# A change to a kernel

A Trainium2 kernel in raw Bass. Each change is traced through the code before it is run; then its result is given, and at the end why.

## The inputs

From the reference program:

~~~python
kernel_name = 'mk_gps_d2_gnn_r8_f89f3c'
~~~

The reference program's inputs, by name, type and shape:

~~~text
x: float32 [1250, 512]
src: int32 [21250]
dst: int32 [21250]
edge_weight: float32 [21250]
L0_gnn_Wp0: float32 [512, 512]
L0_gnn_bp0: float32 [512]
L0_gnn_Wl0: float32 [512, 512]
L0_gnn_bl0: float32 [512]
L0_gnn_Wr0: float32 [512, 512]
L0_gnn_g0: float32 [512]
L0_gnn_be0: float32 [512]
L0_gnn_Wp1: float32 [512, 512]
L0_gnn_bp1: float32 [512]
L0_gnn_Wl1: float32 [512, 512]
L0_gnn_bl1: float32 [512]
L0_gnn_Wr1: float32 [512, 512]
L0_gnn_g1: float32 [512]
L0_gnn_be1: float32 [512]
L0_gnn_Wp2: float32 [512, 512]
L0_gnn_bp2: float32 [512]
L0_gnn_Wl2: float32 [512, 512]
L0_gnn_bl2: float32 [512]
L0_gnn_Wr2: float32 [512, 512]
L0_mix_Wq: float32 [512, 512]
L0_mix_bq: float32 [512]
L0_mix_Wk: float32 [512, 512]
L0_mix_bk: float32 [512]
L0_mix_Wv: float32 [512, 512]
L0_mix_bv: float32 [512]
L0_mix_Wo: float32 [512, 512]
L0_mix_bo: float32 [512]
L0_mix_W1: float32 [512, 256]
L0_mix_b1: float32 [256]
L0_mix_W2: float32 [256, 512]
L0_mix_b2: float32 [512]
L0_mix_g1: float32 [512]
L0_mix_be1: float32 [512]
L0_mix_g2: float32 [512]
L0_mix_be2: float32 [512]
L0_ffn_Wg: float32 [512, 8]
L0_ffn_W1: float32 [8, 512, 256]
L0_ffn_b1: float32 [8, 256]
L0_ffn_W2: float32 [8, 256, 512]
L0_ffn_b2: float32 [8, 512]
L1_gnn_Wm: float32 [512, 256]
L1_gnn_bm: float32 [256]
L1_gnn_W1: float32 [512, 128]
L1_gnn_b1: float32 [128]
L1_gnn_gamma: float32 [128]
L1_gnn_beta: float32 [128]
L1_gnn_W2: float32 [128, 512]
L1_gnn_b2: float32 [512]
L1_mix_W_qkv: float32 [1536, 512]
L1_mix_W_proj: float32 [512, 512]
L1_mix_b_proj: float32 [512]
L1_ffn_Wr_sp: float32 [512, 8]
L1_ffn_br_sp: float32 [8]
L1_ffn_Wr_fq: float32 [512, 8]
L1_ffn_br_fq: float32 [8]
L1_ffn_Ws1: float32 [512, 256]
L1_ffn_bs1: float32 [256]
L1_ffn_Ws2: float32 [256, 512]
L1_ffn_bs2: float32 [512]
L1_ffn_W1_sp: float32 [8, 512, 256]
L1_ffn_b1_sp: float32 [8, 256]
L1_ffn_W2_sp: float32 [8, 256, 512]
L1_ffn_b2_sp: float32 [8, 512]
L1_ffn_W1_fq: float32 [8, 512, 256]
L1_ffn_b1_fq: float32 [8, 256]
L1_ffn_W2_fq: float32 [8, 256, 512]
L1_ffn_b2_fq: float32 [8, 512]
~~~

## The kernel

This version passes the check below. Parts that the changes do not touch are left out, as marked.

~~~python
from contextlib import ExitStack
import numpy as np
import concourse.bass as bass
from concourse import mybir
ALU = mybir.AluOpType
ACT = mybir.ActivationFunctionType
F32 = mybir.dt.float32
F32R = mybir.dt.float32r
BF16 = mybir.dt.bfloat16
I32 = mybir.dt.int32
I16 = mybir.dt.int16
X_AXIS = mybir.AxisListType.X
N = 1250
D = 512
TP = 125
NT = N // TP
KC = D // 128
# ... lines 18 to 73 left out
DENSE = ([("turn", t) for t in range(4)] + [("q", i) for i in range(2)] + [("turn", t) for t in range(4, 8)]
         + [("q", i) for i in range(2, 5)] + [("turn", t) for t in range(8, NT)] + [("q", i) for i in range(5, 12)]
         + all_of("k", NT) + all_of("v", NT) + [("kv", 0), ("ks", 0)])
DJ = {name: j for j, name in enumerate(DENSE)}
DENSE_BANK = [4 + i % 4 if kind == "turn" else i % 4 if kind == "q" else 7 for kind, i in DENSE]
# ... lines 79 to 82 left out
MORE = 1
LEAST = VIS + MORE
# ... lines 85 to 123 left out
def program(nc, A, out):
    ctx = ExitStack()
    with ctx:
# ... lines 127 to 158 left out
        V = sb("V", [128, 4, 512])
        rows = sb("rows", [128, NROW, D])
        home_bc = -(-nc.sbuf_base // 32) * 32
        BC = sb("BC", [128, 2, N + 2])[:, :, 0:N]
# ... lines 163 to 211 left out
        s80 = [sm(80) for _ in range(5)]
# ... lines 213 to 233 left out
        pick = nc.alloc_sbuf_tensor_at("pick", [128, NT, 24], F32R, offset=home_small + 4 * LG0, align_bytes=16)
        heavy_idx = mtop[0:TP, 0:NT].bitcast(I32)
        x_late = [at(AT_Q, (NT - 1) * D)[0:TP, :].rearrange("p (t d) -> p t d", d=D)[:, t, :] for t in range(NT - 1)]
        x_late += [V[0:TP, 3, :]]
        mu = mv[0:TP, :].rearrange("p (t two) -> p t two", two=2)[:, :, 0]
        var = mv[0:TP, :].rearrange("p (t two) -> p t two", two=2)[:, :, 1]
        logits_T = BC[0:8, 0, :]
        heavy_raw = BC[0:16, 0, 0:N // 2].bitcast(I16)
        heavy_top = nc.alloc_sbuf_tensor_at("heavy_top", [128, N], F32R, offset=home_bc, align_bytes=16)
        heavy_c = nc.alloc_sbuf_tensor_at("heavy_c", [128, N], F32R, offset=home_bc + 4 * (N + 2), align_bytes=16)
        tri0 = BC[0:TP, 1, 400:400 + TP]
        lgs2 = V[:, 2, 0:128]
        b2f = V[:, 3, :]
        MfA = A3[0:TP, :].rearrange("p (t d) -> p t d", t=NT)
        MfB = R1[0:TP, 0:NT * 256].rearrange("p (t d) -> p t d", t=NT)
        hg = A3[0:TP, 0:NT * 128].rearrange("p (t d) -> p t d", t=NT)
        flat = rows[:, :, :].rearrange("p s d -> p (s d)")
        xrow = [flat[:, D + D * i:D + D * i + D] for i in range(4)]
        iota128 = rows[0:TP, 2, 0:ST]
        xsT = [V[:, i, :].rearrange("p (k e) -> p k e", k=KC) for i in range(2)]
        hs = [wraw[:, FF * i:FF * i + FF] for i in range(2)]
        hT = [wraw[:, 2 * FF + FF * i:3 * FF + FF * i].rearrange("p (k e) -> p k e", k=2) for i in range(2)]
        ysb = [wraw[:, 4 * FF:4 * FF + D], wraw[:, 4 * FF + D:4 * FF + 2 * D], V[:, 3, :]]
        b1e = V[0:E, 2, :]
        b2e = rows[0:E1 + 1, 0, :]
        _bc = [0]
        def bc(k):
            a = BC[:, 0, _bc[0]:_bc[0] + k]
            _bc[0] += k
            return a
        tri = bc(TP)[0:TP, :]
        k128 = bc(NT)
        t8 = bc(E * E).rearrange("p (e f) -> p e f", e=E)
        i17 = bc(NS)
        pcol = bc(1)
        ntile = bc(E1)
        stile = bc(E1)
        etile = bc(E1)
        cnt16 = bc(E1)
        nk = bc(E1 * NT).rearrange("p (g k) -> p g k", k=NT)
        pp = bc(E1 * E).rearrange("p (g e f) -> p g e f", g=2, e=E)
        cmpE = bc(2 * NS * E).rearrange("p (g i e) -> p g i e", g=2, i=NS)
        exf = bc(2 * NS)
        exi = bc(2 * NS).bitcast(I32)
        ohx = bc(2 * NS)
        slotf = bc(2 * NT)
        sloti = bc(2 * NT).bitcast(I32)
        wk = bc(160)
        backi = bc(2 * NS).bitcast(I32)
        mgate = bc(2 * NS)
        itok = bc(NT)
        assert _bc[0] <= N
        _pk = [AT_R1 + 1384]
        def pk(k):
            a = arena[0:TP, _pk[0]:_pk[0] + k]
            _pk[0] += k
            return a
        oh_place = pk(2 * NT * ST).rearrange("p (g t e) -> p g t e", g=2, t=NT)
        tile_picks = pk(2 * NT * 2 * NS).rearrange("p (g t e) -> p g t e", g=2, t=NT)
        oh_tile = pk(2 * NT * NS).rearrange("p (g t e) -> p g t e", g=2, t=NT)
        tile_f, place_f = pk(2 * NT), pk(2 * NT)
        tile_i = pk(2 * NT).bitcast(I32)
        assert _pk[0] <= AT_R2
        blkQ = small[:, LG0:LG0 + 160].rearrange("p (c m) -> p c m", c=KC)
        blkK = small[:, LG0 + 160:LG0 + 320].rearrange("p (c m) -> p c m", c=KC)
        spread = [V[:, i, 0:KC * WIDE].rearrange("p (c m) -> p c m", c=KC) for i in range(2)]
        head_of = [HL[0:WIDE, 0, 512 * i:512 * i + 512].rearrange("p (c e) -> p c e", c=KC) for i in range(2)]
        shift = mtop[0:40, 16:19]
        esum = mtop[32:40, 0:3]
        etot = mtop[32:40, 3:4]
        slab_home = [at(AT_Q, NT * 500), A1[:, 0:NT * 500], A2[:, 0:NT * 500]]
        def slab_of(i):
            return slab_home[i][0:TP, :].rearrange("p (t e) -> p t e", t=NT)
        wst = [R1[0:TP, NT * 128 * i:NT * 128 * (i + 1)].rearrange("p (t e) -> p t e", t=NT) for i in range(2)]
        wtst = [R1[:, NT * 128 * (2 + i):NT * 128 * (2 + i) + N] for i in range(2)]
        _g = [AT_XX]
        def gr(k, p=128):
            a = arena[0:p, _g[0]:_g[0] + k]
            _g[0] += k
            return a
# ... lines 314 to 323 stand in the diff
        exw = gr(NCH, TP)
        hbf = [gr(NCH // 2, TP).bitcast(BF16) for _ in range(3)]
        assert _g[0] <= AT_ZERO
        dstf = V[0:TP, 1, 176:176 + NCH]
        ew = BC[0:TP, 0, 0:NCH]
        srcf = BC[0:TP, 0, 176:176 + NCH]
        blkf = BC[0:TP, 0, 352:352 + NCH]
        blki = BC[0:TP, 0, 528:528 + NCH].bitcast(I32)
        iota_d = BC[:, 0, 704:704 + BW]
        iota_b = BC[:, 0, 736:736 + NB]
        iota_c = BC[:, 0, 776:780]
        smw = BC[:, 0, 780:784]
        mm2 = BC[:, 0, 784:788]
        bnd_a = BC[:, 0, 800:800 + 2 * NB].rearrange("p (i b) -> p i b", i=2)
        bnd_b = BC[:, 0, 880:880 + 2 * NB].rearrange("p (i b) -> p i b", i=2)
        bnd_v = BC[:, 1, 0:4 * NB].rearrange("p (i b two) -> p i b two", i=2, two=2)
        bnd_c = BC[:, 1, 160:161]
        bnd_f = BC[0:1, 1, 164:164 + 2 * NB].rearrange("p (b two) -> p b two", two=2)
        bnd_i = BC[0:1, 1, 246:246 + 2 * NB].bitcast(I32)
# ... lines 343 to 349 stand in the diff
        ew_top = sem("ew_top")
        ew_spread = sem("ew_spread")
        dst_loaded = sem("dst_loaded")
        src_loaded = sem("src_loaded")
        ew_loaded = sem("ew_loaded")
        ew_max = sem("ew_max")
        cnt_copied = sem("cnt_copied")
        w_reduced = sem("w_reduced")
        xn_stored = sem("xn_stored")
        xn_loaded = sem("xn_loaded")
        wt_stored = [sem(f"wt_stored{i}") for i in range(2)]
        dve_seq = sem("dve_seq")
        pool_seq = sem("pool_seq")
        consts_ready = sem("consts_ready")
        w_loaded = sem("w_loaded")
        w_ready = sem("w_ready")
        w_used = sem("w_used")
        rows_loaded = sem("rows_loaded")
        x_in = [sem(f"x_in{i}") for i in range(2)]
        x_var = sem("x_var")
        x_std = sem("x_std")
        x_scaled = sem("x_scaled")
        x_normed = sem("x_normed")
        x_high = sem("x_high")
        wgl_ready = sem("wgl_ready")
        cols_loaded = sem("cols_loaded")
        exp_done = sem("exp_done")
        dn_full = sem("dn_full")
        dn_free = sem("dn_free")
        e_relu = sem("e_relu")
        e_exp = sem("e_exp")
        staged = sem("staged")
        staged_out = [sem(f"staged_out{i}") for i in range(2)]
        kv_loaded = sem("kv_loaded")
        ktot_added = sem("ktot_added")
        base_summed = sem("base_summed")
        at_full = sem("at_full")
        at_eps = sem("at_eps")
        at_rows = sem("at_rows")
        at_turned = sem("at_turned")
        at_high = sem("at_high")
        at_low = sem("at_low")
        counts_topped = sem("counts_topped")
        out_stored = sem("out_stored")
        oh_ready = sem("oh_ready")
        oh_used = sem("oh_used")
        more_ready = sem("more_ready")
        more_used = sem("more_used")
        bounds_ready = sem("bounds_ready")
        pre_ready = sem("pre_ready")
        blk_full = sem("blk_full")
        turn_full = sem("turn_full")
        turn_free = sem("turn_free")
        wst_stored = [sem(f"wst_stored{i}") for i in range(2)]
        h_low_ready = sem("h_low_ready")
        h_high_ready = sem("h_high_ready")
        heavy_idx_ready = sem("heavy_idx_ready")
        heavy_scattered = sem("heavy_scattered")
        heavy_loaded = sem("heavy_loaded")
        heavy_ready = sem("heavy_ready")
        counts_rounded = sem("counts_rounded")
        row_in = [sem(f"row_in{i}") for i in range(NROW)]
        row_turn = {name: [r for r in STREAM_ROWS if ROW_SLOT[r] == ROW_SLOT[name]].index(name) + 1 for name in STREAM_ROWS}
        var_ready = sem("var_ready")
        std_ready = sem("std_ready")
        shift_scale_ready = sem("shift_scale_ready")
        normed_rows = sem("normed_rows")
        cols_high = sem("cols_high")
        hidden_high = sem("hidden_high")
        hidden_low = sem("hidden_low")
        agg_high = sem("agg_high")
        agg_low = sem("agg_low")
        relu_ready = sem("relu_ready")
        acc_ready = sem("acc_ready")
        acc_stored = [sem(f"acc_stored{g}") for g in range(3)]
        acc_loaded = sem("acc_loaded")
        x_loaded = sem("x_loaded")
        base_loaded = sem("base_loaded")
        b2_loaded = sem("b2_loaded")
        twos_ready = sem("twos_ready")
# ... lines 430 to 1185 left out
        def stream_dve(dve, n, own, settle, row, heads, per_head):
            def stats(src, t):
                own(dve.bn_stats(bnst[0:TP, 6 * t:6 * t + 6], src))
            def spreads(g):
# ... lines 1190 to 1194 left out
                dve.sem_inc(var_ready, 1)
                own(dve.tensor_scalar(u10[0:TP, t0:t1], var[:, t0:t1], LN_EPS, None, ALU.add))
            def scales(site, g):
# ... lines 1198 to 1208 left out
                if site in SHIFTED:
                    own(dve.scalar_tensor_tensor(nbias[0:TP, t0:t1], mu[:, t0:t1], -1.0, r, ALU.mult, ALU.mult))
                    settle()
                    dve.sem_inc(shift_scale_ready, 1)
# ... lines 1213 to 1472 left out
            dve.sem_inc(top_ready, 1)
# ... lines 1474 to 1527 left out
            def shift_out(i):
# ... lines 1529 to 1531 left out
                dve.sem_inc(shift_ready, 1)
# ... lines 1533 to 1553 left out
            dve.sem_inc(heads_spread, 1)
# ... lines 1555 to 1603 left out
            dve.sem_inc(kvb_ready, 1)
# ... lines 1605 to 1749 left out
            dve.sem_inc(onehot_ready, 1)
# ... lines 1751 to 1796 left out
            for g in range(2):
# ... lines 1798 to 1800 left out
                dve.sem_inc(picks_ready, 1)
# ... lines 1802 to 1813 left out
            dve.sem_inc(tile_experts, 1)
            def add_shared(t):
                o = mx_wait(dve, ("sd", t))
                dve.tensor_tensor(R2t[:, t, :], o[0:TP, :], R2t[:, t, :], ALU.add).then_inc(mx_sem(("sd", t)), 1)
                mx_evacuated(dve, ("sd", t))
                dve.sem_inc(base_ready, 1)
            rows_normed(dve, 7, NT)
            for g in range(2):
                add_shared(2 * g)
                add_shared(2 * g + 1)
                o = mx_wait(dve, ("inv", g))
                dve.tensor_scalar(backi[:, NS * g:NS * g + NS], o[:, 0:NS], -1.0, float(N), ALU.mult, ALU.add)\
                    .then_inc(back_ready, 1)
                dve.tensor_copy(mgate[:, NS * g:NS * g + NS], o[:, NS:2 * NS]).then_inc(mx_sem(("inv", g)), 1)
            for t in range(4, NT):
                add_shared(t)
        def load_bounds(eng, regs, g):
            eng.reg_load(regs, bnd_i[0:1, 8 * g:8 * g + 8])
            return [(eng.snap(regs[2 * i], min_val=0, max_val=NCH - LEAST), eng.snap(regs[2 * i + 1], min_val=LEAST, max_val=NCH))
                    for i in range(4)]
        def graph_pe(pe, n, unit, unit_done, v4):
            pe.wait_ge(ew_max, 1)
            pe.transpose(ps[0:1, 6, 0:TP], smw[0:TP, 0:1], ident[0:TP, 0:TP]).then_inc(ew_turned, 1)
            pe.wait_ge(bounds_ready, 1)
            pe.transpose(ps[0:128, 0, 0:TP], dstf[:, 0:128], ident[0:TP, 0:TP])
            pe.transpose(ps[0:NCH - 128, 1, 0:TP], dstf[:, 128:NCH], ident[0:TP, 0:TP]).then_inc(turn_full, 1)
            pe.wait_ge(ew_top, 1)
            pe.matmul(ps[0:TP, 7, 0:2], lhsT=ones2[0:1, 0:1].to_broadcast([1, TP]), rhs=smw[0:1, 2:4], start=True, stop=True,
                      skip_group_check=True).then_inc(ew_spread, 1)
            pe.wait_ge(bounds_ready, 2)
            pe.transpose(ps[0:2 * NB, 2, 0:128], bnd_v[:, 0, :, :].rearrange("p b two -> p (b two)"), ident[:, :])
            pe.transpose(ps[0:2 * NB, 2, 128:NCH],
                         bnd_v[0:NCH - 128, 1, :, :].rearrange("p b two -> p (b two)"),
                         ident[0:NCH - 128, 0:NCH - 128]).then_inc(turn_full, 1)
            pe.wait_ge(bounds_ready, 3)
            pe.transpose(ps[0:1, 3, 0:2 * NB], bnd_c[0:2 * NB, 0:1], ident[0:2 * NB, 0:2 * NB]).then_inc(turn_full, 1)
            def dense_bank(name):
                j = DJ[name]
                b = DENSE_BANK[j]
                if b in DENSE_BANK[:j]:
                    pe.wait_ge(dn_free, j - DENSE_BANK[:j][::-1].index(b))
                return ps[:, b, :]
            def dense_rows(name, t, Hw, Lw):
                o = dense_bank(name)[0:TP, :]
                s = slice(TP * t, TP * t + TP)
                for k in range(KC):
                    pe.matmul(o, lhsT=X0H[:, k, s], rhs=Hw[:, k, :], start=k == 0, stop=False, skip_group_check=True)
                    pe.matmul(o, lhsT=X0H[:, k, s], rhs=Lw[:, k, :], start=False, stop=False, skip_group_check=True)
                    last = pe.matmul(o, lhsT=X0L[:, k, s], rhs=Hw[:, k, :], start=False, stop=k == KC - 1,
                                     skip_group_check=True)
                last.then_inc(dn_full, 1)
            def dense_cols(i, Hw, Lw):
                c0, w = CH[i // KC]
                f = slice(128 * (i % KC), 128 * (i % KC) + 128)
                o = dense_bank(("q", i))[:, 0:w]
                for k in range(KC):
                    pe.matmul(o, lhsT=Hw[:, k, f], rhs=X0H[:, k, c0:c0 + w], start=k == 0, stop=False,
                              skip_group_check=True)
                    pe.matmul(o, lhsT=Lw[:, k, f], rhs=X0H[:, k, c0:c0 + w], start=False, stop=False,
                              skip_group_check=True)
                    last = pe.matmul(o, lhsT=Hw[:, k, f], rhs=X0L[:, k, c0:c0 + w], start=False, stop=k == KC - 1,
                                     skip_group_check=True)
                last.then_inc(dn_full, 1)
            def turn_x(t):
                pe.wait_ge(x_normed, t + 1)
                o = dense_bank(("turn", t))
                for k in range(KC):
                    last = pe.transpose(o[:, TP * k:TP * k + TP], R1t[:, t, 128 * k:128 * k + 128], ident[0:TP, 0:TP])
                last.then_inc(dn_full, 1)
            for t in range(4):
                turn_x(t)
            weights = [v4(w) for w in unit()]
            pe.wait_ge(bounds_ready, 4)
            for name in DENSE[4:NT + 12]:
                if name[0] == "turn":
                    turn_x(name[1])
                else:
                    pe.wait_ge(dn_free, DJ[("turn", GROUPS[name[1] // KC][-1])] + 1)
                    dense_cols(name[1], *weights)
            unit_done()
            pe.wait_ge(pre_ready, 1)
# ... lines 1895 to 1900 stand in the diff
                if b == 6:
                    pe.wait_ge(turn_free, q)
                elif i == 2:
                    pe.wait_ge(turn_free, q - 1)
                for t in range(4 * i, min(4 * i + 4, NT)):
                    last = pe.transpose(ps[:, b, TP * (t - 4 * i):TP * (t - 4 * i) + TP], wst[g % 2][:, t, :],
                                        ident[0:TP, 0:TP])
                last.then_inc(turn_full, 1)
            def kv_part(t):
                pe.wait_ge(kv_loaded, 32 * (t + 1))
                if t == 0:
                    pe.wait_ge(dn_free, DJ[("v", NT - 1)] + 1)
                for c in range(KC):
                    f = slice(128 * c, 128 * c + 128)
                    last = pe.matmul(ps[:, 7, f], lhsT=K0t[:, t, f], rhs=R2t[:, t, f], start=t == 0 and c == 0,
                                     stop=t == NT - 1, skip_group_check=True)
                if t == NT - 1:
                    last.then_inc(dn_full, 1)
            def key_sums():
                pe.wait_ge(dn_free, DJ[("kv", 0)] + 1)
                pe.wait_ge(ktot_added, NT)
                for c in range(KC):
                    last = pe.matmul(ps[:, 7, 2 * c:2 * c + 2], lhsT=ktot[:, 128 * c:128 * c + 128], rhs=ones2[0:TP, :],
                                     start=True, stop=True, skip_group_check=True)
                last.then_inc(dn_full, 1)
            for b in range(NB):
                if b % 4 == 0:
                    bounds = load_bounds(pe, regs, b // 4)
                lo, hi = bounds[b % 4]
                if b < 2:
                    pe.wait_ge(dn_free, DJ[("q", (10, 11)[b])] + 1)
                else:
                    pe.wait_ge(w_reduced, b - 1)
                def visit(buffer, c, start):
                    for t in range(NT):
                        last = pe.matmul(ps[:, 3 * (b % 2) + t // 4, 128 * (t % 4):128 * (t % 4) + 128],
                                         lhsT=buffer[:, 128 * t:128 * t + 128], rhs=pre_flat[:, bass.ds(c * 128, 128)],
                                         start=(start and t % 4 == 0), stop=False, skip_group_check=True)
                    return last
                for i in range(VIS):
                    pe.wait_ge(oh_ready, VIS * b + i + 1)
                    visit(oh[i], lo + i, i == 0).then_inc(oh_used, 1)
# ... lines 1943 to 1950 stand in the diff
                    if kind == "kv":
                        kv_part(t)
                    elif kind == "ks":
                        key_sums()
                    else:
                        if t == 0:
                            weights = [v4(w) for w in unit()]
                        dense_rows((kind, t), t, *weights)
                        if t == NT - 1:
                            unit_done()
                if b >= 5 and b % 4:
                    turn_part((b - 5) // 4, (b - 5) % 4, 6)
            def attend(t):
                b = (6, 0)[t % 2]
                if t == 0:
                    pe.wait_ge(dn_free, len(DENSE))
                    pe.wait_ge(turn_free, 3 * (NG - 1))
                elif t == 1:
                    pe.wait_ge(w_reduced, NB - 1)
                else:
                    pe.wait_ge(at_rows, t - 1)
                for c in range(KC):
                    last = pe.matmul(ps[0:TP, b + c // 2, 130 * (c % 2):130 * (c % 2) + 130],
                                     lhsT=q_part(c)[:, TP * t:TP * t + TP], rhs=kvx[:, c, :, :].rearrange("p h e -> p (h e)"),
                                     start=True, stop=True, skip_group_check=True)
                last.then_inc(at_full, 1)
            def turn_rows(t):
                pe.wait_ge(at_rows, t + 1)
                if t >= 2:
                    pe.wait_ge(at_low, t - 1)
                elif t == 1:
                    pe.wait_ge(w_reduced, NB)
                for k in range(KC):
                    last = pe.transpose(ps[:, 2 + t % 2, TP * k:TP * k + TP], K0t[:, t, 128 * k:128 * k + 128],
                                        ident[0:TP, 0:TP])
                last.then_inc(at_turned, 1)
            attend(0)
            attend(1)
            for t in range(NT):
                turn_rows(t)
                if t + 2 < NT:
                    attend(t + 2)
            for i in range(3):
                turn_part(NG - 1, i, LAST_TURN[i])
        def graph_dve(dve, n, own, settle, row):
            def bounds_to_registers():
                dve.wait_ge(turn_full, 3)
                at_row = ps[0:1, 3, 0:2 * NB].rearrange("p (b two) -> p b two", two=2)
                dve.tensor_scalar(bnd_f[:, :, 0], at_row[:, :, 0], -1.0, float(NCH), ALU.mult, ALU.add).then_inc(dve_seq, 1)
                n.seq += 1
                dve.wait_ge(dve_seq, n.seq)
                dve.tensor_scalar(bnd_f[:, :, 0], bnd_f[:, :, 0], float(NCH - LEAST), None, ALU.min).then_inc(dve_seq, 1)
                n.seq += 1
                dve.wait_ge(dve_seq, n.seq)
                dve.tensor_scalar(bnd_f[:, :, 1], bnd_f[:, :, 0], float(LEAST), None, ALU.add).then_inc(dve_seq, 1)
                n.seq += 1
                dve.wait_ge(dve_seq, n.seq)
                dve.tensor_tensor(bnd_f[:, :, 1], bnd_f[:, :, 1], at_row[:, :, 1], ALU.max).then_inc(dve_seq, 1)
                n.seq += 1
                dve.wait_ge(dve_seq, n.seq)
                dve.tensor_copy(bnd_i, bnd_f.rearrange("p b two -> p (b two)")).then_inc(bounds_ready, 1)
            def q_out(i):
                c0, w = CH[i // KC]
                dve.wait_ge(e_exp, i + 1)
                dve.scalar_tensor_tensor(q_part(i % KC)[:, c0:c0 + w], ps[:, DENSE_BANK[DJ[("q", i)]], 0:w],
                                         bq_more[:, i % KC:i % KC + 1], V[:, i % 4, 0:w], ALU.add, ALU.max)\
                    .then_inc(dn_free, 1)
            def dense_row(kind, t):
                j = t if kind == "k" else NT + t
                dve.wait_ge(dn_full, DJ[(kind, t)] + 1)
                row_ready(dve, "b" + kind)
                if j >= 2:
                    dve.wait_ge(staged_out[j % 2], 16 * (j // 2))
                else:
                    dve.wait_ge(e_exp, 12)
                    dve.wait_ge(dn_free, DJ[("q", 11)] + 1)
                dve.tensor_tensor(V[0:TP, 2 * (j % 2), :], ps[0:TP, 7, :], row("b" + kind), ALU.add).then_inc(dn_free, 1)
                if kind == "v":
                    dve.wait_ge(dn_free, DJ[(kind, t)] + 1)
                    dve.sem_inc(staged, 1)
            def key_out(t):
                dve.wait_ge(e_exp, 12 + t + 1)
                v = V[0:TP, 2 * (t % 2), :]
                dve.scalar_tensor_tensor(v, v, 1.0, V[0:TP, 2 * (t % 2) + 1, :], ALU.add, ALU.max).then_inc(staged, 1)
            def kv_out():
                dve.wait_ge(dn_full, DJ[("kv", 0)] + 1)
                dve.tensor_tensor(kvx[:, :, :, 0:64], ps[:, 7, :].rearrange("p (c h e) -> p c h e", c=KC, h=2),
                                  mask_p[:, :].rearrange("p (h e) -> p h e", h=2).unsqueeze(1).to_broadcast([128, KC, 2, 64]),
                                  ALU.mult).then_inc(dn_free, 1)
            def key_sums_out():
                dve.wait_ge(dn_full, DJ[("ks", 0)] + 1)
                dve.tensor_tensor(kvx[:, :, :, 64:65].rearrange("p c h o -> p c (h o)"),
                                  ps[:, 7, 0:2 * KC].rearrange("p (c two) -> p c two", two=2),
                                  mask_p[:, :].rearrange("p (h e) -> p h e", h=2)[:, :, 0].unsqueeze(1)
                                  .to_broadcast([128, KC, 2]), ALU.mult).then_inc(dn_free, 1)
            sraw, draw = V[0:TP, 0, 0:NCH].bitcast(I32), V[0:TP, 1, 0:NCH].bitcast(I32)
            sizes = (128, NCH - 128)
            dve.wait_ge(ew_loaded, 16)
            dve.tensor_reduce(smw[0:TP, 0:1], ew, X_AXIS, ALU.max).then_inc(ew_max, 1)
            dve.wait_ge(dst_loaded, 16)
            dve.tensor_copy(dstf, draw).then_inc(bounds_ready, 1)
            own(dve.tensor_scalar(blki, draw, 5, None, ALU.logical_shift_right))
            dve.wait_ge(src_loaded, 16)
            own(dve.tensor_copy(srcf, sraw))
# ... lines 2055 to 2061 stand in the diff
            settle()
            dve.wait_ge(consts_ready, CONSTS)
            dve.wait_ge(ew_turned, 1)
            own(dve.tensor_reduce(smw[0:1, 1:2], ps[0:1, 6, 0:TP], X_AXIS, ALU.max))
            settle()
            dve.tensor_scalar(smw[0:1, 2:4], smw[0:1, 1:2].to_broadcast([1, 2]), 0.0, -1.0, ALU.max, ALU.mult)\
                .then_inc(ew_top, 1)
            dve.wait_ge(turn_full, 1)
            for h, k in enumerate(sizes):
                own(dve.tensor_reduce(mm2[0:k, 2 * h:2 * h + 1], ps[0:k, h, 0:TP], X_AXIS, ALU.min))
                own(dve.tensor_reduce(mm2[0:k, 2 * h + 1:2 * h + 2], ps[0:k, h, 0:TP], X_AXIS, ALU.max))
            settle()
            for h, k in enumerate(sizes):
                own(dve.tensor_scalar(bnd_a[0:k, h, :], iota_b[0:k, :], mm2[0:k, 2 * h + 1:2 * h + 2], None, ALU.is_le))
                own(dve.tensor_scalar(bnd_b[0:k, h, :], iota_b[0:k, :], float(BW - 1), mm2[0:k, 2 * h:2 * h + 1],
                                      ALU.add, ALU.is_ge))
            settle()
            for h, k in enumerate(sizes):
                own(dve.tensor_tensor(bnd_a[0:k, h, :], bnd_a[0:k, h, :], bnd_b[0:k, h, :], ALU.mult))
            settle()
            for h, k in enumerate(sizes):
                for w in range(2):
                    own(dve.tensor_scalar(bnd_v[0:k, h, :, w], bnd_a[0:k, h, :], iota_c[0:k, 2 * h + w:2 * h + w + 1], None,
                                          ALU.mult))
            settle()
            dve.sem_inc(bounds_ready, 1)
            own(dve.tensor_tensor(pre[:, 0:NCH, 0, :], iota_d[0:TP, :].unsqueeze(1).to_broadcast([TP, NCH, BW]),
                                  dlow.unsqueeze(2).to_broadcast([TP, NCH, BW]), ALU.is_equal))
            dve.wait_ge(turn_full, 2)
            dve.tensor_reduce(bnd_c[0:2 * NB, 0:1], ps[0:2 * NB, 2, 0:NCH], X_AXIS, ALU.max).then_inc(bounds_ready, 1)
            for t in range(NT):
                if t % 5 == 0:
                    dve.wait_ge(x_in[t // 5], 16)
                own(dve.bn_stats(bnst[0:TP, 6 * t:6 * t + 6], R1t[:, t, :]))
            settle()
            for t in range(NT):
                own(dve.bn_aggr(mv[0:TP, 2 * t:2 * t + 2], bnst[0:TP, 6 * t:6 * t + 6]))
            settle()
            dve.sem_inc(x_var, 1)
            own(dve.tensor_scalar(u10[0:TP, :], var, LN_EPS, None, ALU.add))
            bounds_to_registers()
            dve.wait_ge(x_std, 1)
            own(dve.reciprocal(rstd[0:TP, :], std[0:TP, :]))
            settle()
            own(dve.tensor_tensor(t10[0:TP, :], rstd[0:TP, :], rstd[0:TP, :], ALU.mult))
            settle()
            own(dve.scalar_tensor_tensor(t10[0:TP, :], u10[0:TP, :], -0.5, t10[0:TP, :], ALU.mult, ALU.mult))
            settle()
            own(dve.scalar_tensor_tensor(rstd[0:TP, :], t10[0:TP, :], 1.5, rstd[0:TP, :], ALU.add, ALU.mult))
            settle()
            own(dve.scalar_tensor_tensor(nbias[0:TP, :], mu, -1.0, rstd[0:TP, :], ALU.mult, ALU.mult))
            settle()
            dve.sem_inc(x_scaled, 1)
            def turn_low(t):
                s = slice(TP * t, TP * t + TP)
                dve.wait_ge(x_high, t + 1)
                dve.tensor_tensor(X0L[:, :, s], ps[:, DENSE_BANK[DJ[("turn", t)]], 0:TP * KC]
                                  .rearrange("p (k e) -> p k e", k=KC), X0H[:, :, s].bitcast(F32), ALU.subtract)\
                    .then_inc(dn_free, 1)
            def weighted_part(i):
                own(dve.tensor_copy(hbf[i], exw))
                settle()
                if i < 2:
                    own(dve.tensor_tensor(exw, exw, hbf[i], ALU.subtract))
                own(dve.tensor_tensor(pre[:, 0:NCH, 1 + i, :], pre[:, 0:NCH, 0, :],
                                      hbf[i].unsqueeze(2).to_broadcast([TP, NCH, BW]), ALU.mult))
                settle()
            dve.wait_ge(exp_done, 2)
            weighted_part(0)
            dve.wait_ge(cols_loaded, 32)
            own(dve.tensor_scalar(bq_less, cols[:, COLS["bq"]:COLS["bq"] + 4], -1.0, None, ALU.mult))
            own(dve.tensor_scalar(bq_more, cols[:, COLS["bq"]:COLS["bq"] + 4], 1.0, None, ALU.add))
            settle()
            dve.wait_ge(exp_done, 3)
            dve.tensor_tensor(wgL[:, :, :], wg[:, :].rearrange("p (k e) -> p k e", k=KC), wgH[:, :, :].bitcast(F32),
                              ALU.subtract).then_inc(wgl_ready, 1)
            for j, (kind, i) in enumerate(DENSE[0:NT + 12]):
                if kind == "turn":
                    turn_low(i)
                else:
                    q_out(i)
                if (kind, i) in (("turn", 3), ("turn", 7)):
                    weighted_part(1 + (i == 7))
                    if i == 7:
                        dve.sem_inc(pre_ready, 1)
            dve.wait_ge(bounds_ready, 4)
# ... lines 2148 to 2153 stand in the diff
                if b == 0:
                    dve.wait_ge(xn_stored, 16)
                if b % 4 == 0 and g >= 2:
                    dve.wait_ge(wst_stored[g % 2], 16 * (g // 2))
                    dve.wait_ge(turn_full, 3 + 3 * (g - 1))
                o = ps[0:TP, 3 * (b % 2):3 * (b % 2) + 3, :].rearrange("p m e -> p (m e)")[:, 0:128 * NT]
                dve.tensor_reduce(wst[g % 2][:, :, BW * (b % 4):BW * (b % 4) + BW],
                                  o.rearrange("p (t a e) -> p t e a", a=4, e=BW)[:, :, :, 1:4], X_AXIS, ALU.add)\
                    .then_inc(w_reduced, 1)
                if b % 4 == 3:
                    dve.wait_ge(w_reduced, b + 1)
                    own(dve.tensor_reduce(rs[:, g, :], wst[g % 2], X_AXIS, ALU.add))
                    own(dve.tensor_reduce(rm[:, g, :], CT[:, :, 128 * g:128 * g + 128], X_AXIS, ALU.max))
            for b in range(NB):
                if b % 4 == 0:
                    bounds = load_bounds(dve, regs, b // 4)
                lo, hi = bounds[b % 4]
                def one_hot(buffer, c):
                    return dve.tensor_scalar(buffer, iota_s[0:TP, :], srcx[:, bass.ds(c, 1)], -float(BLK * b),
                                             ALU.subtract, ALU.is_equal)
                for i in range(VIS):
                    if b >= 1:
                        dve.wait_ge(oh_used, VIS * (b - 1) + i + 1)
                    one_hot(oh[i], lo + i).then_inc(oh_ready, 1)
# ... lines 2178 to 2185 stand in the diff
                        dense_row(kind, t)
                    elif kind == "ks":
                        key_sums_out()
                    elif t == NT - 1:
                        kv_out()
                if b - 2 in IN_LOOP and IN_LOOP[b - 2][0] == "k":
                    key_out(IN_LOOP[b - 2][1])
                if b >= 1:
                    read_block(b - 1)
            read_block(NB - 1)
            def attended(t):
                dve.wait_ge(at_eps, t + 1)
                own(dve.reciprocal(s80[1][0:TP, 8 * t:8 * t + 8], s80[0][0:TP, 8 * t:8 * t + 8]))
                settle()
                b = (6, 0)[t % 2]
                o = ps[0:TP, b:b + 2, 0:260].rearrange("p m (h e) -> p m h e", e=65)
                dve.tensor_tensor(K0t[:, t, :].rearrange("p (m h e) -> p m h e", m=2, h=4), o[:, :, :, 0:64],
                                  s80[1][0:TP, 8 * t:8 * t + 8].rearrange("p (m h) -> p m h", m=2).unsqueeze(3)
                                  .to_broadcast([TP, 2, 4, 64]), ALU.mult).then_inc(at_rows, 1)
            def attended_low(t):
                s = slice(TP * t, TP * t + TP)
                dve.wait_ge(at_high, t + 1)
                dve.tensor_tensor(XL[:, :, s], ps[:, 2 + t % 2, 0:TP * KC].rearrange("p (k e) -> p k e", k=KC),
                                  XH[:, :, s].bitcast(F32), ALU.subtract).then_inc(at_low, 1)
            for t in range(NT):
                attended(t)
                if t >= 1:
                    attended_low(t - 1)
            attended_low(NT - 1)
            settle()
            own(dve.tensor_reduce(rsum[0:TP, :], rs.rearrange("p g t -> p t g"), X_AXIS, ALU.add))
            own(dve.tensor_reduce(wtop[0:TP, 0:NT], rm.rearrange("p g t -> p t g"), X_AXIS, ALU.max))
            settle()
            own(dve.tensor_scalar(wtop[0:TP, NT:2 * NT], wtop[0:TP, 0:NT], 4096.0, None, ALU.is_gt))
            own(dve.tensor_scalar(t10[0:TP, :], rsum[0:TP, :], EPS, None, ALU.add))
            own(dve.tensor_scalar(valid[0:TP, :], rsum[0:TP, :], 0.0, None, ALU.is_gt))
            settle()
            dve.sem_inc(counts_topped, 1)
            own(dve.reciprocal(rinv[0:TP, :], t10[0:TP, :]))
            settle()
        def graph_act(act, n):
            act.dma_start(ew, A["ew"]).then_inc(ew_loaded, 16)
            act.dma_start(R1t[:, 5:NT, :], A["x"][:, 5:NT, :]).then_inc(x_in[1], 16)
            act.dma_start(cols[:, :], A["cols"]).then_inc(cols_loaded, 16)
            act.dma_start(wg[:, :], A["wg"]).then_inc(cols_loaded, 16)
            act.wait_ge(consts_ready, CONSTS)
            act.wait_ge(ew_spread, 1)
            act.activation(sm_b, ps[0:TP, 7, 0:1], ACT.Copy).then_inc(exp_done, 1)
            act.wait_ge(exp_done, 1)
            act.activation(exw, ew, ACT.Exp, bias=sm_b).then_inc(exp_done, 1)
            act.wait_ge(cols_loaded, 32)
            act.activation(wgH[:, :, :], wg[:, :].rearrange("p (k e) -> p k e", k=KC), ACT.Copy).then_inc(exp_done, 1)
            act.wait_ge(x_var, 1)
            act.activation(std[0:TP, :], var, ACT.Sqrt, bias=lneps[0:TP, :]).then_inc(x_std, 1)
            act.wait_ge(x_scaled, 1)
            def norm_x(t):
                act.activation(R1t[:, t, :], R1t[:, t, :], ACT.Identity, bias=nbias[0:TP, t:t + 1],
                               scale=rstd[0:TP, t:t + 1]).then_inc(x_normed, 1)
            def turn_high(t):
                j = DJ[("turn", t)]
                act.wait_ge(dn_full, j + 1)
                act.activation(X0H[:, :, TP * t:TP * t + TP],
                               ps[:, DENSE_BANK[j], 0:TP * KC].rearrange("p (k e) -> p k e", k=KC), ACT.Copy)\
                    .then_inc(x_high, 1)
            def query_exp(i):
                c0, w = CH[i // KC]
                v = V[:, i % 4, 0:w]
                act.wait_ge(dn_full, DJ[("q", i)] + 1)
                if i >= 4:
                    act.wait_ge(dn_free, DJ[("q", i - 4)] + 1)
                act.activation(v, ps[:, DENSE_BANK[DJ[("q", i)]], 0:w], ACT.Relu, scale=-1.0, bias=bq_less[:, i % KC:i % KC + 1])\
                    .then_inc(e_relu, 1)
                act.wait_ge(e_relu, i + 1)
                act.activation(v, v, ACT.Exp, scale=-1.0).then_inc(e_exp, 1)
            for t in range(4):
                norm_x(t)
            for t in range(4):
                turn_high(t)
            for t in range(4, NT):
                norm_x(t)
# ... lines 2266 to 2274 left out
            for kind, i in DENSE[4:NT + 12]:
                if kind == "turn":
# ... lines 2277 to 2341 left out
        def _(sp):
# ... lines 2343 to 2402 left out
        def _(pool):
# ... lines 2404 to 2436 left out
            for u in range(len(UNITS)):
# ... lines 2438 to 2460 left out
                if u == 4:
                    pool.wait_ge(zeroed, 16)
                    pool.wait_ge(heavy_idx_ready, 1)
                    for t in range(NT):
                        pool.indirect_dma_start(
                            out=d_heavy, out_offset=bass.IndirectOffsetOnAxis(ap=heavy_idx[:, t:t + 1], axis=0),
# ... lines 2467 to 2489 left out
            def fetch_rows(q):
# ... lines 2491 to 2494 left out
                pool.indirect_dma_start(
                    out=xrow[q % 4], out_offset=None, in_=d_xg,
                    in_offset=bass.IndirectOffsetOnAxis(ap=backi[:, q:q + 1], axis=0), bounds_check=N - 1, oob_is_err=False)\
# ... lines 2498 to 2502 left out
            for q in range(2 * NS):
# ... lines 2504 to 2509 left out
                pool.indirect_dma_start(
                    out=out, out_offset=bass.IndirectOffsetOnAxis(ap=backi[:, q:q + 1], axis=0),
# ... lines 2512 to 2516 left out
        def _(pe):
# ... lines 2518 to 2542 left out
            def hidden(q, e):
# ... lines 2544 to 2550 left out
                for k in range(KC):
                    pe.matmul(o, lhsT=xsT[q % 2][:, k, :], rhs=wbank[g][:, bass.ds(e + FF * k, FF)],
# ... lines 2553 to 2568 left out
            def expert_out(q, e):
# ... lines 2570 to 2574 left out
                for k in range(2):
                    last = pe.matmul(ps[:, 6 + q % 2, :], lhsT=hT[q % 2][:, k, :],
                                     rhs=wbank[q // NS][:, bass.ds(e + 1024 + D * k, D)], start=k == 0, stop=k == 1,
# ... lines 2578 to 2580 left out
            def expert_of(q):
                return pe.value_load(exi[0:1, q:q + 1], min_val=0, max_val=(E - 1) * UNIT)
# ... lines 2583 to 2599 left out
        def _(act):
# ... lines 2601 to 2623 left out
        def _(dve):
# ... lines 2625 to 2704 left out
~~~

## The check

Each version is built for the chip and then run in the instruction-level simulator with its race detector on. The run must end, and the outputs must be finite and agree with the reference within bounds. A version can fail by a data race, a semaphore race, a deadlock, NaN or inf, wrong values, a read of memory that it has not written, or a refusal by the build. The simulator fills memory that was never written with NaN and refuses most reads of bytes that still belong to an earlier tile.

## Change 1, to the kernel above

~~~diff
--- before.py
+++ after.py
@@ -314,10 +314,10 @@
         bq_less, bq_more = gate[:, 0:4], gate[:, 4:8]
         pre_flat = gr(NCP * 64, TP).bitcast(BF16)
         pre = pre_flat.rearrange("p (c a e) -> p c a e", a=4, e=BW)
-        oh = [gr(NT * 64, TP).bitcast(BF16), gr(NT * 64, TP).bitcast(BF16),
+        oh = [gr(NT * 64, TP).bitcast(BF16), BC[0:TP, 0, 0:NT * 64].bitcast(BF16),
               rows[0:TP, 3:5, :].rearrange("p s d -> p (s d)")[:, 0:NT * 64].bitcast(BF16),
               BC[0:TP, 1, 526:526 + NT * 64].bitcast(BF16)]
-        more = [gr(NT * 64, TP).bitcast(BF16) for _ in range(MORE)]
+        more = gr(2 * NT * 64, TP).bitcast(BF16).rearrange("p (i e) -> p i e", i=2)
         iota_s = gr(NT * 64).bitcast(I16)
         srcx = gr(NCP, TP)
         dlow = gr(NCH, TP)
@@ -343,7 +343,7 @@
         sm_b = BC[0:TP, 0, 788:789]
         rs = small[0:TP, LG0 + 160:LG0 + 160 + NG * NT].rearrange("p (g t) -> p g t", g=NG)
         rm = small[0:TP, LG0 + 260:LG0 + 260 + NG * NT].rearrange("p (g t) -> p g t", g=NG)
-        kvx = BC[:, 0, 0:KC * 130].rearrange("p (c h e) -> p c h e", c=KC, h=2)
+        kvx = V[:, :, :].rearrange("p s d -> p (s d)")[:, 512:512 + KC * 130].rearrange("p (c h e) -> p c h e", c=KC, h=2)
         ktot = V[0:TP, 0, :]
         slab_loaded = [sem(f"slab_loaded{i}") for i in range(3)]
         ew_turned = sem("ew_turned")
@@ -1895,6 +1895,8 @@
             mores = pe.alloc_register("pe_mores")
             regs = [pe.alloc_register(f"pe_bound{i}") for i in range(8)]
             pe.reg_mov(mores, 0)
+            turn = pe.alloc_register("pe_turn")
+            pe.reg_mov(turn, 0)
             def turn_part(g, i, b):
                 q = 3 * g + i
                 pe.wait_ge(w_reduced, 4 * g + 4)
@@ -1943,8 +1945,10 @@
                 with pe.Fori(lo + VIS, hi, MORE) as c:
                     for i in range(MORE):
                         pe.wait_ge(more_ready, pe.snap(mores) + 1)
-                        visit(more[i], c + i, False).then_inc(more_used, 1)
+                        side = pe.snap(turn, min_val=0, max_val=1)
+                        visit(more[:, bass.ds(side, 1), :].rearrange("p o e -> p (o e)"), c + i, False).then_inc(more_used, 1)
                         pe.reg_add(mores, mores, 1)
+                        pe.reg_alu(turn, turn, 1, ALU.bitwise_xor)
                 pe.drain().then_inc(blk_full, 1)
                 if b in IN_LOOP:
                     kind, t = IN_LOOP[b]
@@ -2055,7 +2059,7 @@
             settle()
             own(dve.tensor_copy(blkf, blki))
             settle()
-            dve.sem_inc(more_used, MORE)
+            dve.sem_inc(more_used, 2)
             dve.wait_ge(bounds_ready, 1)
             own(dve.scalar_tensor_tensor(srcx[:, 0:NCH], blkf, float(BLK), srcf, ALU.mult, ALU.add))
             own(dve.scalar_tensor_tensor(dlow, blkf, -float(BW), dstf, ALU.mult, ALU.add))
@@ -2148,6 +2152,8 @@
             mores = dve.alloc_register("dve_mores")
             regs = [dve.alloc_register(f"dve_bound{i}") for i in range(8)]
             dve.reg_mov(mores, 0)
+            turn = dve.alloc_register("dve_turn")
+            dve.reg_mov(turn, 0)
             def read_block(b):
                 g = b // 4
                 dve.wait_ge(cnt_copied, b + 1)
@@ -2178,8 +2184,10 @@
                 with dve.Fori(lo + VIS, hi, MORE) as c:
                     for i in range(MORE):
                         dve.wait_ge(more_used, dve.snap(mores) + 1)
-                        one_hot(more[i], c + i).then_inc(more_ready, 1)
+                        side = dve.snap(turn, min_val=0, max_val=1)
+                        one_hot(more[:, bass.ds(side, 1), :].rearrange("p o e -> p (o e)"), c + i).then_inc(more_ready, 1)
                         dve.reg_add(mores, mores, 1)
+                        dve.reg_alu(turn, turn, 1, ALU.bitwise_xor)
                 if b - 1 in IN_LOOP:
                     kind, t = IN_LOOP[b - 1]
                     if kind in ("k", "v"):
~~~

### Trace

1. The hunks, in order.
   - `oh[1]` leaves the `gr` arena for `BC[0:TP, 0, 0:640]`, viewed as BF16.
   - `more` becomes one arena piece of 1280 words, viewed as [TP, 2, 1280] BF16.
   - `kvx` leaves `BC[:, 0, 0:520]` for words 512 to 1031 of flattened `V`, which is `V[:, 1, 0:512]` and `V[:, 2, 0:8]`.
   - PE gets a register `turn`, set to 0.
   - The PE inner loop selects `more[:, side]` and xors `turn` with 1 on each trip.
   - The DVE credit on `more_used` goes from 1 to 2.
   - DVE gets its own `turn`, and its inner loop selects and flips in the same way.

2. Arena space. Before, two `oh` pieces and one `more` piece took 3 * 640 = 1920 words. Now one `oh` piece and 1280 words of `more` take 640 + 1280 = 1920. `iota_s` and every later piece keep their offsets, and `assert _g[0] <= AT_ZERO` sees the same sum. `gr(1280, TP)` bitcast to BF16 is 2560 elements, and i=2 gives e=1280 = 10 * 128, the width `visit` slices.

3. What does `oh[1]` cover in `BC` row 0? Words 0 to 639 cover `ew` (from 0), `srcf` (from 176), `blkf` (from 352) and most of `blki` (from 528). `iota_d` starts at 704, and `iota_b`, `iota_c`, `smw`, `mm2`, `sm_b` and the bounds come after it, so none is hit. `bnd_i`, reread every four blocks by `load_bounds`, is in row 1 at 246. `oh[3]` is in row 1 from 526. No overlap there.

4. Are the covered values dead at the first `one_hot(oh[1], lo + 1)` in block 0?
   - `ew` is read by the DVE max reduction and by ACT in `act.activation(exw, ew, ACT.Exp, bias=sm_b).then_inc(exp_done, 1)`. DVE passes `dve.wait_ge(exp_done, 2)` before `weighted_part(0)`, well ahead of the block loop, and the first `exp_done` increment is waited on by ACT itself before the second. The load of `ew` is covered by `ew_loaded`.
   - `blki`, `blkf` and `srcf` are read by DVE only, for `srcx` and `dlow`, with many settles between them and the loop. PE transposes `dstf`, which lives in `V`, not `BC`.

   These reads are closed by `exp_done` and DVE order.

5. Reuse of `oh[1]`. For b >= 1, DVE waits `oh_used >= 4*(b-1) + i + 1`. For b=1, i=1 that is 2, given by the last matmul of PE's second visit in block 0. The Trainium skill says matmuls complete in program order, so an increment on the last of them covers all ten reads. At b = NB-1 the same formula holds. `kvx` no longer lies in this region, so the middle-of-loop `kv_out` does not destroy a one-hot.

6. The rotation of `more`, with m the running trip over all blocks. Both `turn` registers start at 0 before the block loop and flip once per trip, and neither is reset per block. Both engines load the same bounds, so side = m % 2 on both.
   - m=0: DVE waits 1 and has 2, and writes side 0. `more_ready` becomes 1. PE waits 1 and reads side 0.
   - m=1: DVE waits 2 and has 2, and writes side 1 while PE may still be reading side 0.
   - m=2: DVE waits 3, which is 2 plus PE's first increment, so the visit of m=0 has ended and side 0 is free.
   - m=7: DVE waits 8, which is 2 plus 6, so visits 0 to 5 are done and side 1 was last read by m=5.

   The last trip follows the same rule: m-1 PE increments cover visits 0 to m-2.

7. Can `more_used` be met by a different increment? The credit of 2 is put up by DVE ahead of its own waits. PE's increments need `more_ready`, which first rises after the DVE's first one-hot, so PE cannot be ahead of the credit. Waits from 3 upward need PE increments, which come from one engine in order. `more_ready` is raised only by DVE one-hots, again in order. No deadlock: DVE leads by at most two trips and PE waits for just one.

8. Does a block boundary upset this? `MORE` is 1, so the range lo + 4 to hi takes any length without a remainder. The bounds give hi - lo >= LEAST = 5, so there is at least one trip. An odd number of trips leaves `turn` at 1 on both engines, which is why it must persist. It does.

9. Register order. `side` is snapped before `reg_alu(turn, turn, 1, ALU.bitwise_xor)`, and after the wait, with range 0 to 1. A snap holds the value at that point, and the loop body snaps again on each trip. `bass.ds(side, 1)` on the axis of 2 stays in bounds, and merging o=1 with e=1280 gives [TP, 1280] with unit step. The start offset is side * 2560 bytes, aligned for BF16. The matmul then has a register offset in `lhsT` as well as in `rhs`; `rhs=pre_flat[:, bass.ds(c * 128, 128)]` already had one. The Trainium skill does not say anything against either. The exact signature of `reg_alu` is not visible.

10. Is `V` free when `kv_out` writes `kvx`? Slot 1 held exponentials for even k rows, with `key_out` as their DVE reader, after `e_exp`. The last slot-1 use is t=8. Slot 2 stages odd j, the last being j=19 (v row 9). `kv_out` waits `dn_full` for the kv matmuls, whose last part waits `kv_loaded >= 320`, the return of row 9's k and v. The store and load lines are left out. The load of row 9 has to follow the store of row 9, so the printed count implies that slot 2 has been read out. `ktot` is slot 0, words 0 to 511; `kvx` starts at 512, so they do not touch. ACT's `query_exp` on slots 0 to 3 ended before the k rows, by `e_exp` 12.

11. Are all `kvx` elements written before `attend`? `kv_out` writes e 0:64 and `key_sums_out` writes e 64 for each c and h: 8 * 65 = 520. `attend(0)` waits `dn_free >= len(DENSE)`, after both. Both pieces are within 128 partitions, and the flat view is one unit-step run per partition.

12. What writes `V[:, 1]` or `V[:, 2, 0:8]` before the last `attend` ends? Candidates are `spread` (slots 0 and 1), `lgs2` and `b1e` (slot 2), and `xsT`. `x_late` and `b2f` use slot 3 and stay clear. DVE writers placed after `graph_dve` follow `attended(9)`, which waits `at_eps` 10, after the last `attend` matmuls were read. Their lines, and any DMA into `V`, are left out. The names belong to later stages, and no printed line puts one inside the attention loop.

13. Does `oh[1]` outlive the old tenancy of `BC` row 0? The old `kvx` stayed until the last `attend`, while `oh[1]` ends at block NB-1, which is earlier. Words 520 to 639 are the only extra width; `logits_T`, `heavy_raw` and `heavy_top`, later names there, span the old `kvx` words too.

14. Weighing. Credits, sides, space and lifetimes agree in the printed code. The riskiest new access is `kvx` in `V`, closed on its write side by `dve.wait_ge(dn_full, DJ[("kv", 0)] + 1)`, with later `V` writers unseen. The forecast is a pass, with leftover risk of a race there or of a builder objection to the register-held operands.

Verdict before the run: it passes the check (chance of passing: 80 in 100).

### Result

The version passed the check.

## Why change 1 passed

A near version failed with a data race:

~~~text
RaceCondition: Single-core race (core 0)
WRITE(BC) without proper synchronization with prior op READ(BC) which is PE instruction #2430, but this WRITE is only synchronized with PE instructions through #2415.
Prior Instruction I-8057 :  PE Matmult out=[dt.float32@ps_set+1536:[[4096, 128], [1, 128]]] in=[dt.bfloat16@arena_set:R[PE_tmp_8055][[96624, 125], [1, 128]], dt.bfloat16@BC_set:[[5008, 125], [1, 128]]] start_tensor_calc=False stop_tensor_calc=False tile_size=(128, 128) tile_position=(0, 0) 
[cut]
~~~

From that version to this one:

~~~diff
--- before.py
+++ after.py
@@ -344,5 +344,5 @@
         rs = small[0:TP, LG0 + 160:LG0 + 160 + NG * NT].rearrange("p (g t) -> p g t", g=NG)
         rm = small[0:TP, LG0 + 260:LG0 + 260 + NG * NT].rearrange("p (g t) -> p g t", g=NG)
-        kvx = BC[:, 0, 0:KC * 130].rearrange("p (c h e) -> p c h e", c=KC, h=2)
+        kvx = V[:, :, :].rearrange("p s d -> p (s d)")[:, 512:512 + KC * 130].rearrange("p (c h e) -> p c h e", c=KC, h=2)
         ktot = V[0:TP, 0, :]
         slab_loaded = [sem(f"slab_loaded{i}") for i in range(3)]
~~~

The easiest place to break is the overlap of `oh[1]`, now `BC[0:TP, 0, 0:NT * 64]`, with `kvx`. The near version kept `kvx = BC[:, 0, 0:KC * 130]`, so words 0 to 519 belonged to both. `kv_out` and `key_sums_out` write `kvx` inside the block loop, after DVE has issued the next block's one-hots. They wait only `dn_full`, which PE raises before it visits that block.

The message fits. PE #2430 reads BF16 from `BC_set` with row step 5008, and writes `ps_set+1536`, which is bank 3, the first tile of an odd block. That is likely `visit(oh[1], ...)` with t = 0. The BC write was ordered only through PE #2415; the writer is not named, but the only line that differs moves `kvx`, whose printed writers are `kv_out` and `key_sums_out`.

The line that keeps the passing version right is `kvx = V[:, :, :].rearrange("p s d -> p (s d)")[:, 512:512 + KC * 130]...`: words 512 to 1031 of V, beside `ktot` at 0 to 511. `attend` is held by `pe.wait_ge(dn_free, len(DENSE))`. For `more`, the credit of 2 and one flip per trip on each engine keep the sides in step.

The rule that decides the near version, that a write must be ordered after the prior read, comes from the message.

The trace in hindsight. The forecast was right. Step 5 decided it: it named the `kv_out` write inside the loop as the danger to `oh[1]`. Steps 6 to 8 closed the rotation of `more`, and their counts recompute.

Step 10 inferred from left-out store and load lines that slot 2 is free, and step 12 left later writers of `V` unseen. The pass settles both for the simulator, and also settles step 9's doubt about the `reg_alu` form and the register-held operands for this build. A run on a chip: not run.

To carry over. When a buffer read inside a loop is moved onto memory with a later tenant, check whether that tenant's first write falls inside the loop, and whether its wait covers the reads of the iteration already staged.
